# Edge pass: a third projection bank in PSUM, with the logit tile rehoused beside the window sums

A Trainium2 kernel in raw Bass, reviewed for correctness before it was run.

## The reference

~~~python
import numpy as np
import jax
import jax.numpy as jnp
def _softmax(x, axis=-1):
    return jax.nn.softmax(x, axis=axis)
def _gelu(x):
    return jax.nn.gelu(x, approximate=True)
def _silu(x):
    return jax.nn.silu(x)
def _sigmoid(x):
    return jax.nn.sigmoid(x)
def _layernorm(x, axis=-1, eps=1e-05):
    m = jnp.mean(x, axis=axis, keepdims=True)
    v = jnp.var(x, axis=axis, keepdims=True)
    return (x - m) / jnp.sqrt(v + eps)
def _scatter_add(tgt, idx, src, axis=0):
    return tgt.at[idx].add(src)
def _segment_sum(src, seg, n):
    return jax.ops.segment_sum(src, seg, n)
kernel_name = 'mk_gnn_resnorm_d2_gnn_r32_fd6e8e'
def setup_inputs(seed: int=0):
    np.random.seed(seed)
    _w = jnp.asarray
    def _rec_inputs():
        import jax
        import jax.numpy as jnp
        _gk = jax.random.key(seed)
        x = -0.0005121 + 1.001 * jax.random.normal(jax.random.fold_in(_gk, 1), (3125, 64), jnp.float32)
        src = jax.random.randint(jax.random.fold_in(_gk, 2), (100000,), 0, 3125, jnp.int32)
        dst = jax.random.randint(jax.random.fold_in(_gk, 3), (100000,), 0, 3125, jnp.int32)
        _o = jnp.argsort(dst, stable=True)
        src = src[_o]
        dst = dst[_o]
        return (x, src, dst)
    x, src, dst = _rec_inputs()
    def _L0_gnn_setup():
        import jax, jax.numpy as jnp
        import numpy as np
        NEG_SLOPE = 0.2
        def gatv2_layer(x, src, dst, Wl, Wr, att, bias, n_nodes, heads):
            N, Din = x.shape
            Dh = Wl.shape[1] // heads
            xl = (x @ Wl).reshape(N, heads, Dh)
            xr = (x @ Wr).reshape(N, heads, Dh)
            e = jax.nn.leaky_relu(xl[src] + xr[dst], NEG_SLOPE)
            logits = jnp.einsum('ehd,hd->eh', e, att)
            m = jax.ops.segment_max(logits, dst, num_segments=n_nodes)
            a = jnp.exp(logits - m[dst])
            denom = jax.ops.segment_sum(a, dst, num_segments=n_nodes)
            alpha = a / denom[dst]
            out = jax.ops.segment_sum(alpha[:, :, None] * xl[src], dst, num_segments=n_nodes)
            return out.mean(axis=1) + bias
        key = jax.random.key(seed)
        ks = jax.random.split(key, 12)
        N, E, D, H1, H2 = (50000, 25000, 64, 8, 4)
        x = jax.random.normal(ks[0], (N, D), dtype=jnp.float32)
        edge_index = jax.random.randint(ks[1], (2, E), 0, N, dtype=jnp.int64)
        s = 1.0 / np.sqrt(D)
        W1l = jax.random.normal(ks[2], (D, H1 * D), dtype=jnp.float32) * s
        W1r = jax.random.normal(ks[3], (D, H1 * D), dtype=jnp.float32) * s
        att1 = jax.random.normal(ks[4], (H1, D), dtype=jnp.float32) * s
        b1 = jnp.zeros((D,), dtype=jnp.float32)
        W2l = jax.random.normal(ks[5], (D, H2 * D), dtype=jnp.float32) * s
        W2r = jax.random.normal(ks[6], (D, H2 * D), dtype=jnp.float32) * s
        att2 = jax.random.normal(ks[7], (H2, D), dtype=jnp.float32) * s
        b2 = jnp.zeros((D,), dtype=jnp.float32)
        return {'x': x, 'edge_index': edge_index, 'W1l': W1l, 'W1r': W1r, 'att1': att1, 'b1': b1, 'W2l': W2l, 'W2r': W2r, 'att2': att2, 'b2': b2}
    _L0_gnn_all = _L0_gnn_setup()
    _L0_gnn_in = {k: v for k, v in _L0_gnn_all.items() if k in ('W1l', 'W1r', 'att1', 'b1', 'W2l', 'W2r', 'att2', 'b2')}
    del _L0_gnn_all
    def _L1_gnn_setup():
        import jax, jax.numpy as jnp
        import numpy as np
        N = 3125
        E = 50000
        IN, HID, OUT = (64, 256, 64)
        key = jax.random.key(seed)
        ks = jax.random.split(key, 8)
        x = jax.random.normal(ks[0], (N, IN), dtype=jnp.float32)
        edge_index = jax.random.randint(ks[1], (2, E), 0, N, dtype=jnp.int64)
        def lin(k, fan_in, fan_out):
            bound = 1.0 / np.sqrt(fan_in)
            kw, kb = jax.random.split(k)
            W = jax.random.uniform(kw, (fan_in, fan_out), minval=-bound, maxval=bound, dtype=jnp.float32)
            b = jax.random.uniform(kb, (fan_out,), minval=-bound, maxval=bound, dtype=jnp.float32)
            return (W, b)
        W1, b1 = lin(ks[2], IN, HID)
        W2, b2 = lin(ks[3], HID, HID)
        W3, b3 = lin(ks[4], HID, OUT)
        return {'x': x, 'edge_index': edge_index, 'W1': W1, 'b1': b1, 'W2': W2, 'b2': b2, 'W3': W3, 'b3': b3}
    _L1_gnn_all = _L1_gnn_setup()
    _L1_gnn_in = {k: v for k, v in _L1_gnn_all.items() if k in ('W1', 'b1', 'W2', 'b2', 'W3', 'b3')}
    del _L1_gnn_all
    return {'x': x, 'src': src, 'dst': dst, 'L0_gnn_W1l': _L0_gnn_in['W1l'], 'L0_gnn_W1r': _L0_gnn_in['W1r'], 'L0_gnn_att1': _L0_gnn_in['att1'], 'L0_gnn_b1': _L0_gnn_in['b1'], 'L0_gnn_W2l': _L0_gnn_in['W2l'], 'L0_gnn_W2r': _L0_gnn_in['W2r'], 'L0_gnn_att2': _L0_gnn_in['att2'], 'L0_gnn_b2': _L0_gnn_in['b2'], 'L1_gnn_W1': _L1_gnn_in['W1'], 'L1_gnn_b1': _L1_gnn_in['b1'], 'L1_gnn_W2': _L1_gnn_in['W2'], 'L1_gnn_b2': _L1_gnn_in['b2'], 'L1_gnn_W3': _L1_gnn_in['W3'], 'L1_gnn_b3': _L1_gnn_in['b3']}
def reference(x, src, dst, L0_gnn_W1l, L0_gnn_W1r, L0_gnn_att1, L0_gnn_b1, L0_gnn_W2l, L0_gnn_W2r, L0_gnn_att2, L0_gnn_b2, L1_gnn_W1, L1_gnn_b1, L1_gnn_W2, L1_gnn_b2, L1_gnn_W3, L1_gnn_b3):
    import jax
    import jax.numpy as jnp
    def _L0_gnn_ref(x, edge_index, W1l, W1r, att1, b1, W2l, W2r, att2, b2):
        import jax, jax.numpy as jnp
        import numpy as np
        NEG_SLOPE = 0.2
        def gatv2_layer(x, src, dst, Wl, Wr, att, bias, n_nodes, heads):
            N, Din = x.shape
            Dh = Wl.shape[1] // heads
            xl = (x @ Wl).reshape(N, heads, Dh)
            xr = (x @ Wr).reshape(N, heads, Dh)
            e = jax.nn.leaky_relu(xl[src] + xr[dst], NEG_SLOPE)
            logits = jnp.einsum('ehd,hd->eh', e, att)
            m = jax.ops.segment_max(logits, dst, num_segments=n_nodes)
            a = jnp.exp(logits - m[dst])
            denom = jax.ops.segment_sum(a, dst, num_segments=n_nodes)
            alpha = a / denom[dst]
            out = jax.ops.segment_sum(alpha[:, :, None] * xl[src], dst, num_segments=n_nodes)
            return out.mean(axis=1) + bias
        N = x.shape[0]
        loops = jnp.arange(N, dtype=edge_index.dtype)
        src = jnp.concatenate([edge_index[0], loops])
        dst = jnp.concatenate([edge_index[1], loops])
        h = gatv2_layer(x, src, dst, W1l, W1r, att1, b1, N, 8)
        h = jax.nn.relu(h)
        h = gatv2_layer(h, src, dst, W2l, W2r, att2, b2, N, 4)
        return h
    def _L1_gnn_ref(x, edge_index, W1, b1, W2, b2, W3, b3):
        import jax, jax.numpy as jnp
        import numpy as np
        N = 3125
        E = 50000
        IN, HID, OUT = (64, 256, 64)
        src, dst = (edge_index[0], edge_index[1])
        agg = jax.ops.segment_sum(x[src], dst, num_segments=x.shape[0])
        h = x + agg
        h = jax.nn.relu(h @ W1 + b1)
        h = jax.nn.relu(h @ W2 + b2)
        return h @ W3 + b3
    edge_index = jnp.stack([src, dst])
    x = _layernorm(x + _L0_gnn_ref(x, edge_index, L0_gnn_W1l, L0_gnn_W1r, L0_gnn_att1, L0_gnn_b1, L0_gnn_W2l, L0_gnn_W2r, L0_gnn_att2, L0_gnn_b2), axis=-1)
    x = _layernorm(x + _L1_gnn_ref(x, edge_index, L1_gnn_W1, L1_gnn_b1, L1_gnn_W2, L1_gnn_b2, L1_gnn_W3, L1_gnn_b3), axis=-1)
    return x
_drawn_inputs = setup_inputs
def setup_inputs(seed=0):
    import zlib
    import numpy as np
    out = dict(_drawn_inputs(seed))
    spreads = {'L0_gnn_b1': (0.0, 0.1), 'L0_gnn_b2': (0.0, 0.1)}
    factors = {'L0_gnn_W1r': 64.0,
     'L0_gnn_W2r': 64.0,
     'L0_gnn_att2': 64.0,
     'L1_gnn_b1': 5.012,
     'L1_gnn_b2': 4.003}
    for name, (base, spread) in spreads.items():
        noise = np.random.default_rng([zlib.crc32(name.encode()), seed]).standard_normal(out[name].shape)
        drawn = base * np.exp(spread * noise) if base else spread * noise
        out[name] = jnp.asarray(drawn.astype(out[name].dtype))
    for name, factor in factors.items():
        out[name] = (out[name] * factor).astype(out[name].dtype)
    return out
~~~

## The kernel before

This version passed the check below.

Parts that the change does not touch are left out, as marked.

~~~python
from contextlib import ExitStack
import concourse.bass as bass
from concourse import mybir
F32 = mybir.dt.float32
BF16 = mybir.dt.bfloat16
F16 = mybir.dt.float16
I32 = mybir.dt.int32
ALU = mybir.AluOpType
ACT = mybir.ActivationFunctionType
AX = mybir.AxisListType
N, D, E = 3125, 64, 100000
HID = 256
SLOPE = 0.2
EPS = 1e-5
T = 125
G = E // T
WN = 32
NW = -(-N // WN)
Q = 4
R = 3
U = -(-(G + NW - 1) // (Q * R)) * R
UT = U * Q
SLOTS = UT * T
QT = Q * T
NT = N // T
TG = 5
BG = 3
BLK = 100
NB = UT // BLK
GQ, GR = 4, 4
GU = G // GQ
KT = G // BLK
CH = 120
BIG = 1.5e38
FAR = 1e4
XW = D + 1
PAD = NW * WN
NQ = 5
CU = Q * NQ
NCH = UT // CU
SL = NQ * T
S3 = 3 * D
EN = 8
EW = -(-N // EN)
TURNS = 64
GATHERED = 42
GR_U = 16
PU = Q * GATHERED
EU = GR_U * TURNS
SR = 8
HU = 4
RW = 128
BU = GR_U * SR
EB = EU // BU
KEYS = NT * EN
PB = -(-PU // BLK)
assert PU + EU >= G + EW - 1 and GR_U * EN == 128 and EW <= Q * NW
TR = 64
TF = 16
NF = G // TF
RF = TR // TF
XR = 6
LR = 8
SERVED = (1, 3)
FETCHED = (2, 4)
# ... lines 66 to 121 left out
def sbuf(nc, ctx, name, shape, dt=F32):
    return ctx.enter_context(nc.sbuf_tensor(name, shape, dt))
def psum(nc, ctx, name, shape=(128, 512)):
    return ctx.enter_context(nc.psum_tensor(name, list(shape), F32))
def semaphore(nc, k, name):
    if name not in k.sems:
        k.sems[name] = (k.ctx if name.startswith(("L", "st_")) else k.passes).enter_context(nc.semaphore(name))
# ... lines 129 to 147 left out
def build_staircase(nc, k, a, ctx0, x0):
# ... lines 149 to 160 left out
    with ExitStack() as ctx:
# ... lines 162 to 218 left out
        last_u = sbuf(nc, ctx, "last_u", [1, NF], I32)
        ps = [psum(nc, ctx, f"ps_setup{i}") for i in range(6)]
        s = {n: k.setup.enter_context(nc.semaphore("st_" + n)) for n in (
            "load", "iota", "ident0", "ident", "dve", "dve2", "dve3", "store", "transposed", "pad",
            "load2", "sides", "last", "upto2", "node", "keys", "lim", "x_pad", "dloc", "dl0", "row0", "pre", "pre_dma", "below0", "below", "load3", "src_f", "src_turned", "units", "unit_store")}
        k.setup_sems = dict(s)
        s["gather"] = semaphore(nc, k, "st_gather")
        gather2 = [semaphore(nc, k, f"st_gather2_{g}") for g in range(NT // TG)]
# ... lines 227 to 282 left out
        with nc.Block() as block:
# ... lines 284 to 337 left out
            def _(act):
                act.activation(sgf[:], sg[:], ACT.Copy).then_inc(s["src_f"], 1)
                for t in range(NT):
                    if t:
                        act.wait_ge(s["sides"], t)
                    act.activation(side[:], last_all[:], ACT.Sign, bias=node_half[:, t:t + 1], scale=-1.0,
                                   accum_out=tiles_upto[:, t:t + 1]).then_inc(s["sides"], 1)
                act.wait_ge(s["sides"], NT)
        with nc.Block() as block:
# ... lines 347 to 417 left out
            def _(act):
                for t in range(NT):
                    if t % TG == 0:
                        act.wait_ge(gather2[t // TG], 16 * TG)
                    if t:
                        act.wait_ge(s["upto2"], t)
                    act.activation(side2[:], dst_of[:, t, :], ACT.Sign, bias=node_half[:, t:t + 1], scale=-1.0,
                                   accum_out=edges_upto[:, t:t + 1]).then_inc(s["upto2"], 1)
            @block.tensor
# ... lines 427 to 507 left out
def rows_there(sp, lay, c):
    sp.wait_ge(lay.ld_r[c.slot(XR)], c.uses(XR) * 16 * CU)
    sp.sem_inc(lay.copied, 1)
def load_rows(k, sp, lay, c):
    places = listed(sp, lay, c, 1, (TR - 1) * D)
    sp.wait_ge(lay.fetched_to, counts(sp, f"{lay.nm}need{c.number}_", lay.lists[c.slot(LR)][0:1, 2, CU - 1:CU])[0])
    for n, at in enumerate(places):
        sp.dma_start(lay.xs[c.slot(XR)][:, n, 0:D], lay.tiles[:, bass.ds(at, D)]).then_inc(lay.ld_r[c.slot(XR)], 16)
def serve(k, sp, lay, c):
    sp.wait_ge(lay.ld_w[c.slot(2)], c.uses(2) * 16)
# ... lines 518 to 523 left out
def prepare_layer(nc, k, ctx, lay):
    H = lay.H
    C = H * D // 128
    FR = 128 // H
    HV = WN * H // 128
    lay.C, lay.FR, lay.HV = C, FR, HV
    lay.w_abs = sbuf(nc, ctx, lay.nm + "w_abs", [128, C * 128])
    lay.w_lin = sbuf(nc, ctx, lay.nm + "w_lin", [128, 128 // Q])
    lay.sign = sbuf(nc, ctx, lay.nm + "sign", [128, C])
# ... lines 533 to 535 left out
    lay.head_of = sbuf(nc, ctx, lay.nm + "head_of", [128, HV * 128])
    lay.xs = [sbuf(nc, ctx, f"{lay.nm}e_xs{r}", [T, CU, XW]) for r in range(XR)]
    lay.tiles = sbuf(nc, ctx, lay.nm + "e_tiles", [T, TR * D])
    lay.gath = [semaphore(nc, k, f"{lay.nm}e_gath{r}") for r in range(RF)]
    lay.fetched_to = semaphore(nc, k, lay.nm + "e_fetched_to")
    lay.copied = semaphore(nc, k, lay.nm + "e_copied")
    lay.freed = semaphore(nc, k, lay.nm + "e_freed")
    lay.xw = sbuf(nc, ctx, lay.nm + "e_xw", [3 * WN, 128 + (NW - 1) * D], BF16)
    lay.lists = [sbuf(nc, ctx, f"{lay.nm}e_lists{r}", [1, 3, CU], I32) for r in range(LR)]
    lay.ld_r = [semaphore(nc, k, f"{lay.nm}e_ld_r{r}") for r in range(XR)]
    lay.ld_x = semaphore(nc, k, lay.nm + "e_ld_x")
    lay.listed = semaphore(nc, k, lay.nm + "e_listed")
    lay.ld_w = [semaphore(nc, k, f"{lay.nm}e_ld_w{r}") for r in range(2)]
    lay.node_of = sbuf(nc, ctx, lay.nm + "node_of", [128, HV * 128])
    with ExitStack() as tmp:
# ... lines 551 to 570 left out
        rel = sbuf(nc, tmp, lay.nm + "rel", [T, 2, H * D])
        ps_t = [psum(nc, tmp, f"{lay.nm}ps_t{i}") for i in range(2)]
        ps_z = [psum(nc, tmp, f"{lay.nm}ps_z{i}") for i in range(2)]
        ps_l = psum(nc, tmp, lay.nm + "ps_l")
        s = {n: semaphore(nc, k, "p_" + n) for n in (
            "load", "dve", "iota", "xx", "xT", "xT_copied", "z", "relu", "used", "lin", "part", "rest", "x3", "ones")}
        with nc.Block() as block:
            @block.sync
# ... lines 579 to 596 left out
            def _(pool):
# ... lines 598 to 601 left out
                pool.iota(head_i[:], [[1, HV], [0, WN], [HV, H // HV]], base=0, channel_multiplier=0).then_inc(s["iota"], 1)
                for r in range(XR):
                    pool.memset(lay.xs[r][:, :, D:XW], 1.0).then_inc(s["ones"], 1)
                pool.memset(lay.xw[:, 0:128 - D], 0.0).then_inc(s["ones"], 1)
                pool.wait_ge(s["ones"], XR + 1)
                fetch_tiles(k, pool, lay, 0, 2)
            @block.vector
            def _(dve):
# ... lines 610 to 618 left out
                for c in range(C):
                    f = slice(c * FR, (c + 1) * FR)
                    link(dve.tensor_tensor(lay.w_abs[:, c * 128:(c + 1) * 128].rearrange("p (h r) -> p h r", h=H),
                                           w_raw[:].rearrange("p (h d) -> p h d", h=H)[:, :, f],
                                           att_abs[:].rearrange("p (h d) -> p h d", h=H)[:, :, f], ALU.mult))
                link(dve.memset(lay.w_lin[:], 0.0))
                link(dve.tensor_tensor(w_att[:], w_raw[:], att_row[:], ALU.mult))
                link(dve.tensor_reduce(lay.w_lin[:, 0:H], w_att[:].rearrange("p (h d) -> p h d", h=H), AX.X, ALU.add))
                link(dve.tensor_scalar(lay.w_lin[:, 0:H], lay.w_lin[:, 0:H], SLOPE, None, ALU.mult))
                for c in range(C):
                    f = slice(c * FR, (c + 1) * FR)
# ... lines 630 to 667 left out
                dve.tensor_tensor(lay.self_logit[:].rearrange("p t h -> p (t h)"),
                                  lay.self_logit[:].rearrange("p t h -> p (t h)"),
                                  ps_l[0:T, 0:NT * H], ALU.add).then_inc(s["used"], 1)
            @block.tensor
            def _(pe):
                def turn(t):
                    if t >= 2:
                        pe.wait_ge(s["xT_copied"], t - 1)
                    pe.transpose(ps_t[t % 2][:, 0:T], xx[:, t, :], k.ident[0:T, 0:T]).then_inc(s["xT"], 1)
                pe.wait_ge(s["dve"], 1)
                pe.wait_ge(s["xx"], 1)
                turn(0)
                for t in range(NT):
                    if t + 1 < NT:
                        turn(t + 1)
                    pe.wait_ge(s["xT_copied"], t + 1)
                    if t == 0:
                        pe.wait_ge(s["dve"], C + 7)
                    if t >= 2:
                        pe.wait_ge(s["relu"], t - 1)
                    pe.matmul(ps_z[t % 2][0:T, 0:H * D], xxT[t % 3][:], lay.w_abs[:],
                              start=True, stop=True).then_inc(s["z"], 1)
                    pe.matmul(ps_l[0:T, t * H:(t + 1) * H], xxT[t % 3][:], lay.w_lin[:, 0:H],
                              start=True, stop=True).then_inc(s["lin"], 1)
            @block.scalar
            def _(act):
                def copy_xT(t):
                    act.wait_ge(s["xT"], t + 1)
                    if t >= 3:
                        act.wait_ge(s["lin"], t - 2)
                    act.activation(xxT[t % 3][:], ps_t[t % 2][:, 0:T], ACT.Copy).then_inc(s["xT_copied"], 1)
                act.activation(x3[:, :, 0, :], lay.x_node[:], ACT.Copy).then_inc(s["part"], 1)
                act.activation(xx[:, :, D:2 * D], lay.x_node[:], ACT.Copy).then_inc(s["xx"], 1)
                act.wait_ge(s["rest"], 1)
                act.activation(x3[:, :, 1, :], rest[:], ACT.Copy).then_inc(s["part"], 1)
                copy_xT(0)
                for t in range(NT):
                    if t + 1 < NT:
                        copy_xT(t + 1)
                    act.wait_ge(s["z"], t + 1)
                    if t >= 2:
                        act.wait_ge(s["used"], 2 * t - 2)
                    act.activation(rel[:, t % 2, :], ps_z[t % 2][0:T, 0:H * D], ACT.Relu,
                                   scale=1.0 - SLOPE).then_inc(s["relu"], 1)
def edge_pass(nc, k, lay):
    H, C, HV = lay.H, lay.C, lay.HV
    SLACK = lay.slack
    HL = H // HV
    ZR = 2
    NE = 3 * C
    VX = HV * XW
    LAST = NCH + 4
    SCALE = 2 * 128
    with ExitStack() as ctx:
        ph, nm = "e_", lay.nm + "e_"
        dlb = [sbuf(nc, ctx, f"{nm}dlb{r}", [3 * WN, CU * T], BF16) for r in range(SLACK)]
        oht = [sbuf(nc, ctx, f"{nm}oht{r}", [3 * WN, CU * T], BF16) for r in range(2)]
        ohc = [sbuf(nc, ctx, f"{nm}ohc{r}", [T, CU, WN]) for r in range(2)]
        row = [sbuf(nc, ctx, f"{nm}row{r}", [128, CU + 1]) for r in range(2)]
        both = [sbuf(nc, ctx, f"{nm}lim{r}", [128, 2, SL + 1]) for r in range(SLACK)]
        lim = [both[r][:, 0, :] for r in range(SLACK)]
        pre = [both[r][:, 1, 0:SL] for r in range(SLACK)]
        xT = [sbuf(nc, ctx, f"{nm}xT{r}", [128, QT]) for r in range(5)]
        rl = [sbuf(nc, ctx, f"{nm}rl{r}", [128, QT]) for r in range(NE)]
        f = [sbuf(nc, ctx, f"{nm}f{r}", [128, QT]) for r in range(3)]
        lg = [sbuf(nc, ctx, f"{nm}lg{r}", [128, SL]) for r in range(3)]
        fw = sbuf(nc, ctx, nm + "fw", [128, SL])
        mx = [sbuf(nc, ctx, f"{nm}mx{r}", [128, SL]) for r in range(2)]
        cin = [sbuf(nc, ctx, f"{nm}cin{r}", [128, 1]) for r in range(2)]
        fall = sbuf(nc, ctx, nm + "fall", [128, 2])
        falls = [sbuf(nc, ctx, f"{nm}falls{r}", [128, Q]) for r in range(2)]
        where = [sbuf(nc, ctx, f"{nm}where{r}", [128, HV * 128]) for r in range(2)]
        scl = [sbuf(nc, ctx, f"{nm}scl{r}", [128, HV, Q]) for r in range(2)]
        keep = [sbuf(nc, ctx, f"{nm}keep{r}", [128, HV, Q]) for r in range(2)]
        me = [sbuf(nc, ctx, f"{nm}me{r}", [T, CU, H]) for r in range(2)]
        ae = [sbuf(nc, ctx, f"{nm}ae{r}", [T, CU, H]) for r in range(2)]
        p = [sbuf(nc, ctx, f"{nm}p{r}", [T, NQ, HV, WN, HL])[:] for r in range(3 if lay.norm else 2)]
        if not lay.norm:
            p.append(lay.next_node[:].rearrange("p t d -> p (t d)")[:, 0:NQ * WN * H].rearrange(
                "p (i v n h) -> p i v n h", i=NQ, v=HV, n=WN))
        acc = [sbuf(nc, ctx, f"{nm}acc{r}", [128, Q, VX]) for r in range(NQ)]
        ps_x = [psum(nc, ctx, f"{nm}ps_x{r}") for r in range(2)]
        ps_z = [psum(nc, ctx, f"{nm}ps_z{r}") for r in range(ZR)]
        ps_l = psum(nc, ctx, nm + "ps_l")
        ps_t = psum(nc, ctx, nm + "ps_t")
        ps_v = [psum(nc, ctx, f"{nm}ps_v{r}") for r in range(2)]
        s = {n: semaphore(nc, k, ph + n) for n in (
            "init", "x_ready", "xT_ready", "z_ready", "relu_done", "combined",
            "logit_ready", "logit_copied", "oht_ready", "ohc_ready", "row_ready", "scan", "less", "falls_ready", "exp", "turned",
            "left", "keep_ready", "p_ready", "v_ready", "chain")}
        xs, xw, ld_x, ld_r = lay.xs, lay.xw, lay.ld_x, lay.ld_r
        ld_d = [semaphore(nc, k, f"{ph}ld_d{r}") for r in range(SLACK)]
        ld_l = [semaphore(nc, k, f"{ph}ld_l{r}") for r in range(SLACK)]
        m_store = [semaphore(nc, k, f"{ph}m_store{r}") for r in range(2)]
        v_store = [semaphore(nc, k, f"{ph}v_store{r}") for r in range(NQ)]
        lay.max_in = semaphore(nc, k, lay.nm + "max_in")
        GB = 16 * CU
        LIM = 1 if lay.norm else 2
        INITS = 2 + SLACK
        SCANS = Q + 6
        LEFT = 5
        def four(tile, cols):
            return tile[0:T, 0:cols * 128].rearrange("p (i j x) -> p j i x", j=Q, x=128 // Q)[:, :, :, 0:H]
        def units(tile, i0, i1):
            return tile[:].rearrange("p (j i) h -> p j i h", i=NQ)[:, :, i0:i1, :]
        with nc.Block() as block:
            @block.gpsimd
            def _(pool):
                fetch_tiles(k, pool, lay, lay.fetched, NF)
                for r in range(2):
                    pool.wait_ge(m_store[r], 16 * ((NCH + 1 - r) // 2))
                for i in range(NT):
                    pool.indirect_dma_start(lay.node_max[:, i, :], None, lay.max_d,
                                            bass.IndirectOffsetOnAxis(k.max_idx[:, i:i + 1], 0)).then_inc(lay.max_in, 16)
            @block.sync
            def _(sp):
                sp.wait_ge(s["init"], INITS)
                def limits(c):
                    r = c.slot(SLACK)
                    if c.after(SLACK):
                        sp.wait_ge(s["falls_ready"], c.val(1, 1 - SLACK))
                    for j in range(Q):
                        at = c.val(CU * T, j * SL)
                        sp.dma_start(both[r][32 * j:32 * j + H, :, 0:SL],
                                     bass.AP(k.lim_d.tensor, at, [[0, H], [SLOTS, 2], [1, SL]])).then_inc(ld_l[r], 16)
                def body(c, q):
                    if q:
                        return
                    r = c.slot(SLACK)
                    if c.there():
                        if c.after(SLACK):
                            sp.wait_ge(s["oht_ready"], c.val(1, 1 - SLACK))
                        sp.dma_start(dlb[r][:], bass.AP(k.dloc_d.tensor, c.val(CU * T), [[0, 3 * WN], [1, CU * T]])).then_inc(ld_d[r], 16)
                    b = c.back(LIM)
                    if c.after(LIM) and b.there():
                        limits(b)
                    if c.there() and c.after(lay.served):
                        if c.after(XR):
                            sp.wait_ge(s["v_ready"], c.val(CU, CU * (1 - XR)))
                        serve(k, sp, lay, c)
                    b = c.back(4)
                    if c.after(4) and b.there():
                        sp.wait_ge(s["left"], b.val(LEFT, 2))
                        sp.dma_start(bass.AP(lay.max_d.tensor, b.val(CU * H), [[UT * H, T], [1, CU * H]]),
                                     me[b.slot(2)][:].rearrange("p u h -> p (u h)")).then_inc(m_store[b.slot(2)], 16)
                chunks(sp, LAST, body)
                for r in range(2):
                    sp.wait_ge(m_store[r], 16 * ((NCH + 1 - r) // 2))
            @block.tensor
            def _(pe):
                def turn(c, q, blocks):
                    r = c.slot(XR)
                    if q == 0:
                        pe.wait_ge(ld_r[r], c.uses(XR) * GB)
                        pe.wait_ge(s["oht_ready"], c.val(1, 1))
                    if c.after(1) or q >= 2:
                        pe.wait_ge(s["xT_ready"], c.val(NQ, q - 1))
                    ps = ps_x[(c.slot(2) * NQ + q) % 2]
                    for j in range(Q):
                        n = j * NQ + q
                        pe.matmul(ps[:, j * T:(j + 1) * T], xw[:, bass.ds(blocks[n], 128)],
                                  oht[c.slot(2)][:, n * T:(n + 1) * T], start=True, stop=True)
                    for j in range(Q):
                        n = j * NQ + q
                        ins = pe.transpose(ps[0:D, j * T:(j + 1) * T], xs[r][:, n, 0:D], k.ident[0:T, 0:T])
                    ins.then_inc(s["x_ready"], 1)
                def window_blocks(c):
                    pe.wait_ge(lay.listed, c.val(1, 1))
                    return listed(pe, lay, c, 0, (NW - 1) * D)
                def project(c, q, part):
                    g = c.slot(XR) * NQ + q
                    if part == 0:
                        pe.wait_ge(s["xT_ready"], c.val(NQ, q + 1))
                    if c.after(1) or C * q + part >= ZR:
                        pe.wait_ge(s["relu_done"], c.val(NQ * C, q * C + part - ZR + 1))
                    pe.matmul(ps_z[part % ZR][:, 0:QT], lay.w_abs[:, part * 128:(part + 1) * 128], xT[q][:],
                              start=True, stop=True).then_inc(s["z_ready"], 1)
                def reduce(c, q):
                    g = c.slot(XR) * NQ + q
                    if c.after(1) or q:
                        pe.wait_ge(s["logit_copied"], c.val(NQ, q))
                    pe.wait_ge(s["combined"], c.val(NQ * (C - 1), (q + 1) * (C - 1)))
                    for j in range(Q):
                        pe.matmul(ps_l[32 * j:32 * j + 32, 0:T], lay.w_lin[:],
                                  xT[q][:, j * T:(j + 1) * T], start=True, stop=False)
                    for j in range(Q):
                        ins = pe.matmul(ps_l[32 * j:32 * j + 32, 0:T], lay.sign_sum[:],
                                        f[g % 3][:, j * T:(j + 1) * T], start=False, stop=True)
                    ins.then_inc(s["logit_ready"], 1)
                def maxima_out(c):
                    if c.after(1):
                        pe.wait_ge(s["left"], c.val(LEFT))
                    pe.wait_ge(s["less"], c.val(1, 1))
                    for i in range(4):
                        ins = pe.transpose(ps_t[0:T, i * 128:(i + 1) * 128], mx[c.slot(2)][:, i * T:(i + 1) * T], k.ident[:])
                    ins.then_inc(s["turned"], 1)
                def fifth_out(c):
                    pe.wait_ge(s["left"], c.val(LEFT, 1))
                    pe.wait_ge(s["exp"], c.val(1, 1))
                    pe.wait_ge(s["falls_ready"], c.val(1, 1))
                    pe.transpose(ps_t[0:T, 0:128], mx[c.slot(2)][:, 4 * T:SL], k.ident[:])
                    pe.transpose(ps_t[0:T, 128:256], lg[c.slot(3)][:, 4 * T:SL], k.ident[:])
                    for v in range(HV):
                        ins = pe.matmul(ps_t[:, SCALE + v * Q:SCALE + (v + 1) * Q], where[c.slot(2)][:, v * 128:(v + 1) * 128],
                                        falls[c.slot(2)][:], start=True, stop=True)
                    ins.then_inc(s["turned"], 1)
                def weights_out(c):
                    pe.wait_ge(s["left"], c.val(LEFT, 4))
                    for i in range(4):
                        ins = pe.transpose(ps_t[0:T, i * 128:(i + 1) * 128], lg[c.slot(3)][:, i * T:(i + 1) * T], k.ident[:])
                    ins.then_inc(s["turned"], 1)
                def sums(c, q, n):
                    u = Q * q + n
                    st = c.slot(XR) * Q + u // NQ
                    if u % NQ == 0:
                        pe.wait_ge(s["p_ready"], c.val(Q, u // NQ + 1))
                    if n % 2 == 0 and (c.after(1) or u >= 4):
                        pe.wait_ge(s["chain"], c.val(CU, u - 2))
                    for v in range(HV):
                        for half in range(2):
                            ins = pe.matmul(ps_v[u // 2 % 2][64 * half:64 * half + 64, u % 2 * VX + v * XW:u % 2 * VX + (v + 1) * XW],
                                            p[st % 3][:, u % NQ, v, WN // 2 * half:WN // 2 * (half + 1), :].rearrange("e n h -> e (n h)"),
                                            xs[c.slot(XR)][:, u, :], start=True, stop=True)
                    if n % 2:
                        ins.then_inc(s["v_ready"], 2)
                pe.wait_ge(s["init"], INITS)
                blocks = []
                def body(c, q):
                    if c.there():
                        turn(c, q, blocks)
                    zc, zq = lag(c, q, 1)
                    bc, bq = lag(c, q, 15)
                    rc, rq = lag(c, q, 3)
                    if c.after(3) and bc.there():
                        for n in range(Q):
                            sums(bc, bq, n)
                    if (c.after(1) or q >= 1) and zc.there():
                        for part in range(C):
                            project(zc, zq, part)
                    if q == NQ - 1 and c.back(-1).there():
                        blocks[:] = window_blocks(c.back(-1))
                    if (c.after(1) or q >= 3) and rc.there():
                        reduce(rc, rq)
                    b = c.back(2)
                    if c.after(2) and b.there():
                        if q == 0:
                            maxima_out(b)
                        if q == 1:
                            fifth_out(b)
                        if q == 2:
                            weights_out(b)
                pe.wait_ge(lay.ld_x, 16)
                blocks[:] = window_blocks(fixed(0))
                chunks(pe, LAST, body)
            @block.scalar
            def _(act):
                def copy_xT(c, q):
                    act.wait_ge(s["x_ready"], c.val(NQ, q + 1))
                    if c.after(1):
                        act.wait_ge(s["logit_ready"], c.val(NQ, q - 4))
                    act.activation(xT[q][:], ps_x[(c.slot(2) * NQ + q) % 2][:, 0:QT], ACT.Copy).then_inc(s["xT_ready"], 1)
                def relu(c, q, part):
                    n = (c.slot(XR) * NQ + q) * C + part
                    act.wait_ge(s["z_ready"], c.val(NQ * C, q * C + part + 1))
                    if part == 0 and (c.after(1) or q >= 3):
                        act.wait_ge(s["combined"], c.val(NQ * (C - 1), (C - 1) * (q - 2)))
                    act.activation(rl[n % NE][:], ps_z[part % ZR][:, 0:QT], ACT.Relu, scale=1.0 - SLOPE).then_inc(s["relu_done"], 1)
                def copy_logit(c, q):
                    g = c.slot(XR) * NQ + q
                    act.wait_ge(s["logit_ready"], c.val(NQ, q + 1))
                    if q == 0 and c.after(3):
                        act.wait_ge(s["turned"], c.val(3, -6))
                    act.activation(lg[c.slot(3)][:, q * T:(q + 1) * T], ps_l[:, 0:T],
                                   ACT.Copy).then_inc(s["logit_copied"], 1)
                def exponentials(c):
                    act.wait_ge(s["less"], c.val(1, 1))
                    act.activation(lg[c.slot(3)][:], lg[c.slot(3)][:], ACT.Exp).then_inc(s["exp"], 1)
                def leave_maxima(c):
                    act.wait_ge(s["turned"], c.val(3, 1))
                    if c.after(2):
                        act.wait_ge(m_store[c.slot(2)], c.uses(2, 0) * 16)
                    act.activation(units(me[c.slot(2)], 0, 4), four(ps_t, 4), ACT.Copy).then_inc(s["left"], 1)
                def leave_fifth(c):
                    act.wait_ge(s["turned"], c.val(3, 2))
                    if c.after(2):
                        act.wait_ge(s["p_ready"], c.val(Q, -Q))
                        act.wait_ge(s["keep_ready"], c.val(1, -1))
                    fifth = ps_t[0:T, 0:256].rearrange("p (b j x) -> p b j x", b=2, j=Q)
                    act.activation(units(me[c.slot(2)], 4, 5)[:, :, 0, :], fifth[:, 0, :, 0:H], ACT.Copy).then_inc(s["left"], 1)
                    act.activation(units(ae[c.slot(2)], 4, 5)[:, :, 0, :], fifth[:, 1, :, 0:H], ACT.Copy).then_inc(s["left"], 1)
                    act.activation(scl[c.slot(2)][:].rearrange("p v j -> p (v j)"), ps_t[:, SCALE:SCALE + HV * Q],
                                   ACT.Exp).then_inc(s["left"], 1)
                def leave_weights(c):
                    act.wait_ge(s["turned"], c.val(3, 3))
                    act.activation(units(ae[c.slot(2)], 0, 4), four(ps_t, 4), ACT.Copy).then_inc(s["left"], 1)
                def store(c, q):
                    act.wait_ge(s["chain"], c.val(CU, Q * (q + 1)))
                    act.dma_start(bass.AP(lay.v_d.tensor, c.val(CU * WN * H * XW, q * Q * WN * H * XW),
                                          [[VX, 128], [WN * H * XW, Q], [1, VX]]), acc[q][:]).then_inc(v_store[q], 16)
                act.wait_ge(s["init"], INITS)
                def body(c, q):
                    lc, lq = lag(c, q, 4)
                    if (c.after(1) or q >= 4) and lc.there():
                        copy_logit(lc, lq)
                    b = c.back(2)
                    if c.after(2) and b.there():
                        if q == 1:
                            leave_maxima(b)
                        if q == 2:
                            leave_fifth(b)
                        if q == 3:
                            leave_weights(b)
# ... lines 980 to 994 left out
            def _(dve):
# ... lines 996 to 1009 left out
                def combine(c, q, part):
                    g = c.slot(XR) * NQ + q
                    dve.wait_ge(s["relu_done"], c.val(NQ * C, C * q + part + 1))
                    if part == 1 and (c.after(1) or q >= 3):
                        dve.wait_ge(s["logit_ready"], c.val(NQ, q - 2))
                    if part > 1:
                        dve.wait_ge(s["combined"], c.val(NQ * (C - 1), (C - 1) * q + part - 1))
                    dve.scalar_tensor_tensor(out=f[g % 3][:], in0=rl[(C * g + part) % NE][:], scalar=lay.sign[:, part:part + 1],
                                             in1=rl[(C * g) % NE][:] if part == 1 else f[g % 3][:],
                                             op0=ALU.mult, op1=ALU.add).then_inc(s["combined"], 1)
                def scan_done(c, n):
# ... lines 1021 to 1068 left out
                def weigh(c, j):
                    n = c.slot(XR) * Q + j
                    if j == 0:
                        dve.wait_ge(s["left"], c.val(LEFT, LEFT))
# ... lines 1073 to 1080 left out
                def run(c, q, n):
# ... lines 1082 to 1092 left out
                    if u % NQ:
                        ins = dve.scalar_tensor_tensor(out=to, in0=prev, scalar=row[c.slot(2)][:, u:u + 1],
                                                       in1=ps_v[u // 2 % 2][:, u % 2 * VX:(u % 2 + 1) * VX], op0=ALU.mult, op1=ALU.add)
                    else:
                        for v in range(HV):
                            x = slice(v * XW, (v + 1) * XW)
                            ins = dve.scalar_tensor_tensor(out=to[:, x], in0=prev[:, x], scalar=keep[c.slot(2)][:, v, u // NQ:u // NQ + 1],
                                                           in1=ps_v[u // 2 % 2][:, u % 2 * VX + v * XW:u % 2 * VX + (v + 1) * XW],
                                                           op0=ALU.mult, op1=ALU.add)
                    ins.then_inc(s["chain"], 1)
# ... lines 1103 to 1150 left out
def merge_nodes(nc, k, lay, finish):
    H = lay.H
    CK = H // 2
    with ExitStack() as tmp:
# ... lines 1155 to 1166 left out
        o = sbuf(nc, tmp, nm + "o", [T, NT, D])
        ps_t = [psum(nc, tmp, f"{nm}ps_t{i}") for i in range(2)]
        ps_o = [psum(nc, tmp, f"{nm}ps_o{i}") for i in range(2)]
        ps_b = [psum(nc, tmp, f"{nm}ps_b{i}") for i in range(2)]
        ps_c = psum(nc, tmp, nm + "ps_c")
        ps_s = psum(nc, tmp, nm + "ps_s")
        s = {n: semaphore(nc, k, ph + n) for n in (
            "load", "coef", "weighted", "exp", "agg", "turned", "copied", "proj", "mean", "back", "out", "fin", "finb", "store")}
        gather = [semaphore(nc, k, f"{nm}gather{g}") for g in range(NT // TG)]
        with nc.Block() as block:
# ... lines 1177 to 1234 left out
            def _(act):
# ... lines 1236 to 1240 left out
                def mean(t):
# ... lines 1242 to 1244 left out
                    act.activation(oT[t % 2][:], ps_o[t % 2][0:D, 0:T], ACT.Identity, bias=bias[:, 0:1],
                                   scale=1.0 / H).then_inc(s["mean"], 1)
                act.wait_ge(s["load"], 48)
                exponentials()
# ... lines 1249 to 1324 left out
def count_tables(nc, k, a, tab, lay):
    nm = "t_"
    winhot, row_of, key_of, rows_n, keys_n, wins_n, unit = tab.winhot, tab.row_of, tab.key_of, tab.rows_n, tab.keys_n, tab.wins_n, tab.unit
    s = {n: semaphore(nc, k, nm + n) for n in ("iota", "load", "before", "dve", "split", "picked")}
    with ExitStack() as ctx:
# ... lines 1330 to 1358 left out
        HALF = EU // 2
        ps = [psum(nc, ctx, f"{nm}ps_pick{i}") for i in range(6)]
        ps_n = psum(nc, ctx, nm + "ps_n")
        with nc.Block() as block:
            @block.sync
# ... lines 1364 to 1451 left out
def neighbour_sums(nc, k, tab, table, x_node):
    PAIRS = GR_U // 2
    HR, KR, CR, PQ = 3, 10, 3, 4
    W4 = WN * D // Q
    AT = [0, 0, 0, 5, 9, 13, 17, 21, NT]
    winhot, row_of, key_of, rows_n, keys_n, wins_n, unit = tab.winhot, tab.row_of, tab.key_of, tab.rows_n, tab.keys_n, tab.wins_n, tab.unit
    with ExitStack() as octx:
# ... lines 1459 to 1461 left out
        s = {n: semaphore(nc, k, nm + n) for n in (
# ... lines 1463 to 1480 left out
        with ExitStack() as ctx:
# ... lines 1482 to 1490 left out
            agg = sbuf(nc, ctx, nm + "agg", [NW, WN * D])
            ps_c = [psum(nc, ctx, f"{nm}ps_c{r}") for r in range(2)]
            ps_s = psum(nc, ctx, nm + "ps_s")
            ps_p = psum(nc, ctx, nm + "ps_p")
            ps_w = [psum(nc, ctx, f"{nm}ps_w{r}") for r in range(Q)]
            gath = [semaphore(nc, k, f"{nm}gath{r}") for r in range(PQ)]
            stored = [semaphore(nc, k, f"{nm}stored{r}") for r in range(SR)]
            p_stored = [semaphore(nc, k, f"{nm}p_stored{r}") for r in range(PQ)]
            blk_in = [semaphore(nc, k, f"{nm}blk_in{r}") for r in range(2)]
            load = [semaphore(nc, k, f"{nm}load{b}") for b in range(PB)]
            GB = 16 * Q
# ... lines 1502 to 1669 left out
def dense_layers(nc, k, a, out, x_node):
    KC = HID // 128
    BW = 500
    with ExitStack() as tmp:
# ... lines 1674 to 1687 left out
        mean, var, std = (sbuf(nc, tmp, nm + n, [T, NT]) for n in ("mean", "var", "std"))
        ps_t = [psum(nc, tmp, f"{nm}ps_t{i}") for i in range(2)]
        ps = [psum(nc, tmp, f"{nm}ps{i}") for i in range(4)]
        ps_o = [psum(nc, tmp, f"{nm}ps_o{i}") for i in range(2)]
        s = {n: semaphore(nc, k, nm + n) for n in (
            "load", "agg", "added", "turned", "copied", "product", "relu", "mm3", "out", "fin", "finb", "store")}
        blocks = [(n0, min(BW, N - n0)) for n0 in range(0, N, BW)]
        NBK = len(blocks)
        steps = [(1, 0)] + [st for b in range(1, NBK) for st in ((1, b), (2, b - 1))] + [(2, NBK - 1)]
        relus = lambda layer, b: KC * (steps.index((layer, b)) + 1)
        with nc.Block() as block:
# ... lines 1699 to 1775 left out
            def _(act):
                act.wait_ge(s["load"], 96)
                n = 0
                for layer, b in steps:
                    n0, w = blocks[b]
                    h, bias = (h1, b1) if layer == 1 else (h2, b2)
                    for c in range(KC):
                        act.wait_ge(s["product"], n + 1)
                        act.activation(h[:, c, n0:n0 + w], ps[n % 4][:, 0:w], ACT.Relu,
                                       bias=bias[:, c:c + 1]).then_inc(s["relu"], 1)
                        n += 1
# ... lines 1787 to 1790 left out
def build(nc, a, out):
# ... lines 1792 to 1794 left out
    def dram(name, shape, dt=F32):
        return nc.dram_tensor(name, shape, dt, kind="Internal").ap()
# ... lines 1797 to 1857 left out
_INS = ["x", "src", "dst", "L0_gnn_W1l", "L0_gnn_W1r", "L0_gnn_att1", "L0_gnn_b1", "L0_gnn_W2l", "L0_gnn_W2r",
        "L0_gnn_att2", "L0_gnn_b2", "L1_gnn_W1", "L1_gnn_b1", "L1_gnn_W2", "L1_gnn_b2", "L1_gnn_W3", "L1_gnn_b3"]
def kernel(**inputs):
# ... lines 1861 to 1866 left out
    for name in _INS:
        arr = np.ascontiguousarray(inputs[name])
        arrays[f"in_{name}_dram"] = arr
        args[name] = nc.dram_tensor(f"in_{name}_dram", arr.shape, _mybir.dt.from_np(arr.dtype),
                                    kind="ExternalInput").ap()
    out = nc.dram_tensor("out_dram", (N, D), _mybir.dt.float32, kind="ExternalOutput").ap()
# ... lines 1873 to 1876 left out
~~~

## The change

The edge pass gives the attention projection three PSUM banks instead of two, so that the tensor engine can run further ahead of the scalar engine's ReLU. All eight banks are already taken, so the logit tile `ps_l` gives up its own bank and moves into the unused columns behind the two window-sum units in `ps_v[0]`. Producer and consumer both index the projection ring by a running part number, so that a ring of three stays in step across steps and chunks.

~~~diff
--- before.py
+++ after.py
@@ -712,9 +712,9 @@
 def edge_pass(nc, k, lay):
     H, C, HV = lay.H, lay.C, lay.HV
     SLACK = lay.slack
     HL = H // HV
-    ZR = 2
+    ZR = 3
     NE = 3 * C
     VX = HV * XW
     LAST = NCH + 4
     SCALE = 2 * 128
@@ -747,11 +747,11 @@
                 "p (i v n h) -> p i v n h", i=NQ, v=HV, n=WN))
         acc = [sbuf(nc, ctx, f"{nm}acc{r}", [128, Q, VX]) for r in range(NQ)]
         ps_x = [psum(nc, ctx, f"{nm}ps_x{r}") for r in range(2)]
         ps_z = [psum(nc, ctx, f"{nm}ps_z{r}") for r in range(ZR)]
-        ps_l = psum(nc, ctx, nm + "ps_l")
         ps_t = psum(nc, ctx, nm + "ps_t")
         ps_v = [psum(nc, ctx, f"{nm}ps_v{r}") for r in range(2)]
+        ps_l = ps_v[0][:, 2 * VX:2 * VX + T]
         s = {n: semaphore(nc, k, ph + n) for n in (
             "init", "x_ready", "xT_ready", "z_ready", "relu_done", "combined",
             "logit_ready", "logit_copied", "oht_ready", "ohc_ready", "row_ready", "scan", "less", "falls_ready", "exp", "turned",
             "left", "keep_ready", "p_ready", "v_ready", "chain")}
@@ -839,9 +839,10 @@
                     if part == 0:
                         pe.wait_ge(s["xT_ready"], c.val(NQ, q + 1))
                     if c.after(1) or C * q + part >= ZR:
                         pe.wait_ge(s["relu_done"], c.val(NQ * C, q * C + part - ZR + 1))
-                    pe.matmul(ps_z[part % ZR][:, 0:QT], lay.w_abs[:, part * 128:(part + 1) * 128], xT[q][:],
+                    z = (c.slot(XR) * NQ + q) * C + part
+                    pe.matmul(ps_z[z % ZR][:, 0:QT], lay.w_abs[:, part * 128:(part + 1) * 128], xT[q][:],
                               start=True, stop=True).then_inc(s["z_ready"], 1)
                 def reduce(c, q):
                     g = c.slot(XR) * NQ + q
                     if c.after(1) or q:
@@ -930,9 +931,9 @@
                     n = (c.slot(XR) * NQ + q) * C + part
                     act.wait_ge(s["z_ready"], c.val(NQ * C, q * C + part + 1))
                     if part == 0 and (c.after(1) or q >= 3):
                         act.wait_ge(s["combined"], c.val(NQ * (C - 1), (C - 1) * (q - 2)))
-                    act.activation(rl[n % NE][:], ps_z[part % ZR][:, 0:QT], ACT.Relu, scale=1.0 - SLOPE).then_inc(s["relu_done"], 1)
+                    act.activation(rl[n % NE][:], ps_z[n % ZR][:, 0:QT], ACT.Relu, scale=1.0 - SLOPE).then_inc(s["relu_done"], 1)
                 def copy_logit(c, q):
                     g = c.slot(XR) * NQ + q
                     act.wait_ge(s["logit_ready"], c.val(NQ, q + 1))
                     if q == 0 and c.after(3):
~~~

## The check

The check is the build for the chip, then a run in the instruction-level simulator with its race detector on. The run must end, and the outputs must be finite and agree with the reference within bounds. The ways it can end:

A. it passes
B. a data race: two accesses to the same memory (SBUF, PSUM or DRAM) that nothing orders, a PSUM bank conflict among them
C. a semaphore race: a wait that different increments can meet, or an increment or clear that is not ordered with a wait and can change what the wait sees
D. deadlock or hang: instructions wait on each other for ever, whether the build finds the cycle, the simulator stops, or the run times out
E. NaN or inf turns up in an output or on the way
F. wrong values: finite, but they differ from the reference by more than the check allows
G. a read of memory that was never written or still holds another tile's data, or an access out of bounds
H. the build refuses the kernel: no space, an operand or instruction that the hardware rules do not allow, or a check of the builder such as low-precision accumulation
I. the chip stops the program with an error

## The review, before the run

**Space.** `ps_x` 2, `ps_z` 3, `ps_t` 1 and `ps_v` 2 make eight banks. With H=8, VX=130 and `ps_l` takes columns 260 to 385. With H=4, VX=65 and it takes 130 to 255. Both stay below 512 and clear of the sums, which end at `2*VX`. Slicing a slice is already done for `p` and `both`. The build should accept this.

**Projection ring.** Writer and reader use the same number, `(c.slot(XR)*NQ+q)*C+part`. It wraps after 6·5·4=120 or 6·5·2=60, both multiples of 3, so the bank sequence does not jump. Global part G waits for `relu_done` ≥ G−2, which means the ReLU of G−3 has finished, the last user of that bank. The guard `C*q+part >= ZR` skips exactly the first three. Safe.

**Semaphores and progress.** No increment or wait was added. The only altered wait, on `relu_done`, became weaker, so no new cycle can form.

**Accumulation bits.** `reduce` opens a group in each of the four quadrants with `start=True` and closes each with `start=False, stop=True`. No `sums` matmul lies between them in PE order. The `start=True` of `sums` clears bits across the bank, but only before or after a complete group, and the logit data stays. Values should be right. Every logit cell is written before `copy_logit` reads it.

**The `ps_v[0]` bank (least trust).** Three engines now use this one bank:
- PE writes the sums and the logits.
- ACT reads the logits in `copy_logit`.
- DVE reads the sums in `run`.

The Trainium skill's PSUM page says two engines on one bank and quadrant collide even at disjoint columns, and that the guard must be by bank. The old waits protect columns only.

*ACT read against PE write.* Number the steps s = 5c+q. At step 14 PE runs `reduce` for step 11 and raises `logit_ready` to 12. ACT then does `ps_l[:, 0:T]` under `act.wait_ge(s["logit_ready"], ...)`.

PE goes on to step 15. `turn` waits for `ld_r`, `oht_ready` and `xT_ready` ≥ 14, so for the copy of step 13. Then `sums` for chunk 0 writes units 0 and 1 into `ps_v[0]`, waiting only for `p_ready`; the `chain` wait is skipped for u<4. Neither chain of waits passes through `copy_logit` of step 11, which comes later in ACT's stream at lag 4.

On PE, `logit_copied` is waited on only in `reduce`, which follows `sums` in the body. The matmul into `ps_v[0]` and the ACT read of `ps_v[0]` are therefore unordered. The sums of units 0 and 1 cover all 128 partitions through the two 64-partition halves, so every quadrant is shared. The pattern repeats each step while sums and logits are both running. Later the `chain` wait orders PE behind DVE only.

*DVE read against PE write.* After `v_ready` for units 4q and 4q+1, DVE may start `run` on `ps_v[0]`. In the same step PE's `reduce` writes the logit columns. It waits for `logit_copied` and `combined`, neither of which names `chain`. DVE's body is not shown, so its order might cover part of this, but no wait states it.

*ACT read against DVE read.* Nothing orders these two either.

Before the change `ps_l` had its own bank guarded both ways by `logit_ready` and `logit_copied`. `ps_v` alternated by pairs, with `chain` awaited before a bank was refilled. Both were exclusive by bank, and the visible `ps_t` hand-overs still are.

**What would save it.** Byte ranges never overlap. A detector that compares only addresses would see nothing, and the numbers would be correct. That is the one route to a pass.

Chances: A 19%, B 74%, C 1%, D 1%, E 0.5%, F 2%, G 0.5%, H 1%, I 1%.

Forecast: B

## The result

The version failed with a data race.

~~~text
PsumBankConflict: PSUM bank conflict (core 0): Activation READ(L1_e_ps_v0) and the earlier PE WRITE(L1_e_ps_v0) both use PSUM bank 6, partitions 0-31, and nothing orders them: the earlier instruction is PE instruction #391 and engine Activation is only synchronized with PE instructions through #378. Two engines may not access one 2048-byte PSUM bank within the same 32-partition quadrant at the same time, reads included and whether or not their bytes overlap (here partitions 0-63 on PE and 0-127 on Activation): the bank is one single-ported RAM per partition and the hardware does not arbitrate. On trn2 the NEFF runs to completion and NRT reports TRAINIUM_NC_ERROR_TYPE_PSUM_COLLISION (NRT_EXEC_COMPLETED_WITH_ERR, code 1004), a colliding read can return corrupted data and a colliding Activation or DVE write is mostly dropped; measured for every pairing of a PE write, an Activation read or write and a DVE read or write in one block, clean across quadrants and across banks. Order the two with a semaphore wait, or put them on different banks. (neuron-cc's scheduler fences such pairs, in a pass concourse does not run; Tile serializes the accesses to each PSUM bank.)
Prior Instruction I-10219 :  PE Matmult out=[dt.float32@L1_e_ps_v0_set+130:[[512, 64], [1, 65]]] in=[dt.float32@L1_e_xs0_set+65:[[1300, 125], [1, 65]], dt.float32@L1_e_p0_set+256:[[1280, 125], [1, 64]]] start_tensor_calc=True stop_tensor_calc=True tile_size=(128, 64) tile_position=(0, 0) 
Current Instruction I-24851 : ACT Activation wait:S[e_logit_ready]>=12 out=[dt.float32@L1_e_lg2_set+125:[[625, 128], [1, 125]]] in=[dt.float32@L1_e_ps_v0_set+260:[[512, 128], [1, 125]], 0, 1, 0] func=ActivationFunctionType.Copy  update:S[e_logit_copied]++1
~~~

## The repair

A later version passed the same check. Against the failing version:

~~~diff
--- before.py
+++ after.py
@@ -707,19 +707,19 @@
                     act.wait_ge(s["z"], t + 1)
                     if t >= 2:
                         act.wait_ge(s["used"], 2 * t - 2)
                     act.activation(rel[:, t % 2, :], ps_z[t % 2][0:T, 0:H * D], ACT.Relu,
                                    scale=1.0 - SLOPE).then_inc(s["relu"], 1)
 def edge_pass(nc, k, lay):
     H, C, HV = lay.H, lay.C, lay.HV
     SLACK = lay.slack
     HL = H // HV
-    ZR = 3
+    ZR = 2
     NE = 3 * C
     VX = HV * XW
     LAST = NCH + 4
     SCALE = 2 * 128
     with ExitStack() as ctx:
         ph, nm = "e_", lay.nm + "e_"
         dlb = [sbuf(nc, ctx, f"{nm}dlb{r}", [3 * WN, CU * T], BF16) for r in range(SLACK)]
         oht = [sbuf(nc, ctx, f"{nm}oht{r}", [3 * WN, CU * T], BF16) for r in range(2)]
         ohc = [sbuf(nc, ctx, f"{nm}ohc{r}", [T, CU, WN]) for r in range(2)]
@@ -742,21 +742,21 @@
         me = [sbuf(nc, ctx, f"{nm}me{r}", [T, CU, H]) for r in range(2)]
         ae = [sbuf(nc, ctx, f"{nm}ae{r}", [T, CU, H]) for r in range(2)]
         p = [sbuf(nc, ctx, f"{nm}p{r}", [T, NQ, HV, WN, HL])[:] for r in range(3 if lay.norm else 2)]
         if not lay.norm:
             p.append(lay.next_node[:].rearrange("p t d -> p (t d)")[:, 0:NQ * WN * H].rearrange(
                 "p (i v n h) -> p i v n h", i=NQ, v=HV, n=WN))
         acc = [sbuf(nc, ctx, f"{nm}acc{r}", [128, Q, VX]) for r in range(NQ)]
         ps_x = [psum(nc, ctx, f"{nm}ps_x{r}") for r in range(2)]
         ps_z = [psum(nc, ctx, f"{nm}ps_z{r}") for r in range(ZR)]
+        ps_l = psum(nc, ctx, nm + "ps_l")
         ps_t = psum(nc, ctx, nm + "ps_t")
         ps_v = [psum(nc, ctx, f"{nm}ps_v{r}") for r in range(2)]
-        ps_l = ps_v[0][:, 2 * VX:2 * VX + T]
         s = {n: semaphore(nc, k, ph + n) for n in (
             "init", "x_ready", "xT_ready", "z_ready", "relu_done", "combined",
             "logit_ready", "logit_copied", "oht_ready", "ohc_ready", "row_ready", "scan", "less", "falls_ready", "exp", "turned",
             "left", "keep_ready", "p_ready", "v_ready", "chain")}
         xs, xw, ld_x, ld_r = lay.xs, lay.xw, lay.ld_x, lay.ld_r
         ld_d = [semaphore(nc, k, f"{ph}ld_d{r}") for r in range(SLACK)]
         ld_l = [semaphore(nc, k, f"{ph}ld_l{r}") for r in range(SLACK)]
         m_store = [semaphore(nc, k, f"{ph}m_store{r}") for r in range(2)]
         v_store = [semaphore(nc, k, f"{ph}v_store{r}") for r in range(NQ)]
@@ -834,20 +834,19 @@
                 def window_blocks(c):
                     pe.wait_ge(lay.listed, c.val(1, 1))
                     return listed(pe, lay, c, 0, (NW - 1) * D)
                 def project(c, q, part):
                     g = c.slot(XR) * NQ + q
                     if part == 0:
                         pe.wait_ge(s["xT_ready"], c.val(NQ, q + 1))
                     if c.after(1) or C * q + part >= ZR:
                         pe.wait_ge(s["relu_done"], c.val(NQ * C, q * C + part - ZR + 1))
-                    z = (c.slot(XR) * NQ + q) * C + part
-                    pe.matmul(ps_z[z % ZR][:, 0:QT], lay.w_abs[:, part * 128:(part + 1) * 128], xT[q][:],
+                    pe.matmul(ps_z[part % ZR][:, 0:QT], lay.w_abs[:, part * 128:(part + 1) * 128], xT[q][:],
                               start=True, stop=True).then_inc(s["z_ready"], 1)
                 def reduce(c, q):
                     g = c.slot(XR) * NQ + q
                     if c.after(1) or q:
                         pe.wait_ge(s["logit_copied"], c.val(NQ, q))
                     pe.wait_ge(s["combined"], c.val(NQ * (C - 1), (q + 1) * (C - 1)))
                     for j in range(Q):
                         pe.matmul(ps_l[32 * j:32 * j + 32, 0:T], lay.w_lin[:],
                                   xT[q][:, j * T:(j + 1) * T], start=True, stop=False)
@@ -893,24 +892,25 @@
                         ins.then_inc(s["v_ready"], 2)
                 pe.wait_ge(s["init"], INITS)
                 blocks = []
                 def body(c, q):
                     if c.there():
                         turn(c, q, blocks)
                     zc, zq = lag(c, q, 1)
                     bc, bq = lag(c, q, 15)
                     rc, rq = lag(c, q, 3)
-                    if c.after(3) and bc.there():
-                        for n in range(Q):
-                            sums(bc, bq, n)
-                    if (c.after(1) or q >= 1) and zc.there():
-                        for part in range(C):
-                            project(zc, zq, part)
+                    for half in range(2):
+                        if c.after(3) and bc.there():
+                            sums(bc, bq, 2 * half)
+                            sums(bc, bq, 2 * half + 1)
+                        if (c.after(1) or q >= 1) and zc.there():
+                            for part in range(C // 2 * half, C // 2 * (half + 1)):
+                                project(zc, zq, part)
                     if q == NQ - 1 and c.back(-1).there():
                         blocks[:] = window_blocks(c.back(-1))
                     if (c.after(1) or q >= 3) and rc.there():
                         reduce(rc, rq)
                     b = c.back(2)
                     if c.after(2) and b.there():
                         if q == 0:
                             maxima_out(b)
                         if q == 1:
@@ -926,19 +926,19 @@
                     act.wait_ge(s["x_ready"], c.val(NQ, q + 1))
                     if c.after(1):
                         act.wait_ge(s["logit_ready"], c.val(NQ, q - 4))
                     act.activation(xT[q][:], ps_x[(c.slot(2) * NQ + q) % 2][:, 0:QT], ACT.Copy).then_inc(s["xT_ready"], 1)
                 def relu(c, q, part):
                     n = (c.slot(XR) * NQ + q) * C + part
                     act.wait_ge(s["z_ready"], c.val(NQ * C, q * C + part + 1))
                     if part == 0 and (c.after(1) or q >= 3):
                         act.wait_ge(s["combined"], c.val(NQ * (C - 1), (C - 1) * (q - 2)))
-                    act.activation(rl[n % NE][:], ps_z[n % ZR][:, 0:QT], ACT.Relu, scale=1.0 - SLOPE).then_inc(s["relu_done"], 1)
+                    act.activation(rl[n % NE][:], ps_z[part % ZR][:, 0:QT], ACT.Relu, scale=1.0 - SLOPE).then_inc(s["relu_done"], 1)
                 def copy_logit(c, q):
                     g = c.slot(XR) * NQ + q
                     act.wait_ge(s["logit_ready"], c.val(NQ, q + 1))
                     if q == 0 and c.after(3):
                         act.wait_ge(s["turned"], c.val(3, -6))
                     act.activation(lg[c.slot(3)][:, q * T:(q + 1) * T], ps_l[:, 0:T],
                                    ACT.Copy).then_inc(s["logit_copied"], 1)
                 def exponentials(c):
                     act.wait_ge(s["less"], c.val(1, 1))
~~~

## Which parts matter

Each of these was run through the same check:

- the repair without its part at lines 843 to 844 (from `z = (c.slot(XR) * NQ + q) * C + part`) of the failing version: passed the check
- the repair without its part at lines 902 to 907 (from `if c.after(3) and bc.there():`) of the failing version: passed the check
- the repair without its part at lines 935 to 935 (from `act.activation(rl[n % NE][:], ps_z[n % ZR][:, 0:QT], ACT.Relu, scale=1`) of the failing version: passed the check
- only the part of the repair at lines 751 to 753 (from `ps_t = psum(nc, ctx, nm + "ps_t")`) of the failing version: was refused by the build ("AssertionError: ran out of PSUM while allocating tensor L1_e_ps_v1 (dt.float32[128, 512]) /   line 1874, in kernel: build(nc, args, out) /   line 1852, in build: edge_pass(nc, k, lay)")
- only the part of the repair at lines 843 to 844 (from `z = (c.slot(XR) * NQ + q) * C + part`) of the failing version: failed with a data race ("PsumBankConflict: PSUM bank conflict (core 0): Activation READ(L1_e_ps_z0) and the earlier PE WRITE(L1_e_ps_z0) both use PSUM bank 2, partitions 0-31, and nothing orders them: the earlier instruction is PE instruction #123 and engine Activation is only synchronized with PE instructions through #114. Two engines may not access one 2048-byte PSUM bank within the same 32-partition quadrant at the same time, reads included and whether or not their bytes overlap (here partitions 0-127 on PE and 0-127 on Activation): the bank is one single-ported RAM per parti")
- only the part of the repair at lines 935 to 935 (from `act.activation(rl[n % NE][:], ps_z[n % ZR][:, 0:QT], ACT.Relu, scale=1`) of the failing version: failed with a data race ("PsumBankConflict: PSUM bank conflict (core 0): Activation READ(L1_e_ps_z0) and the earlier PE WRITE(L1_e_ps_z0) both use PSUM bank 2, partitions 0-31, and nothing orders them: the earlier instruction is PE instruction #125 and engine Activation is only synchronized with PE instructions through #123. Two engines may not access one 2048-byte PSUM bank within the same 32-partition quadrant at the same time, reads included and whether or not their bytes overlap (here partitions 0-127 on PE and 0-127 on Activation): the bank is one single-ported RAM per parti")

## Why

The fault is `ps_l = ps_v[0][:, 2 * VX:2 * VX + T]`. It places the logits in the PSUM bank that holds half of the window sums. The columns are disjoint, but the bank now has PE, ACT and DVE as users, and the existing waits guard columns only.

**The two instructions.** The printed ACT instruction waits for `S[e_logit_ready]>=12` and writes `lg2` at column 125. In `copy_logit` that is chunk 2, q=1, which is step 11 when steps are numbered 5c+q. It reads from `ps_v0` column 260, which is `2 * VX` with VX=130.

The printed PE instruction writes `ps_v0` at column 130 on 64 partitions, from `xs0` at offset 65 and `p0` at offset 256. With H=8 that is unit 1 of chunk 0 in `sums`, v=0, half=0.

**The order of events.** PE's body runs `reduce` at lag 3, so the logits of step 11 are finished in PE's step 14. In step 15, PE runs `turn` and then `sums` for chunk 0.
- `turn` is 4 matmuls and 4 transposes.
- Unit 0 of `sums` is 4 matmuls.
- The next matmul is unit 1, v=0, half=0.

That makes 8+4+1 = 13 instructions after the last `reduce` matmul. It matches the message, in which ACT is synchronized through #378 and the conflicting write is #391.

ACT reads these logits at lag 4, in its own step 15. Its wait on `logit_ready` reaches only the `reduce`. In the other direction, PE waits for `logit_copied` only in `reduce`, which comes after `sums` in the body. For chunk 0 the `chain` wait is skipped for u<4. The increment of `p_ready` is not printed; it presumably comes from DVE's `weigh`, where the visible wait is on `left`, whose last increment for chunk 0 is made by `leave_weights` in ACT's step 13. No printed wait therefore orders the sums and the copy.

**What the repair does.** Two parts belong together:
- `ps_l = psum(nc, ctx, nm + "ps_l")` gives the logits their own bank again. There `logit_ready` and `logit_copied` order PE and ACT both ways.
- `ZR = 2` frees that bank. Applying the `ps_l` part alone was refused with "ran out of PSUM", because 2+3+1+1+2 makes nine banks.

This is a cure: the two accesses no longer share a bank. Its price is the third projection bank that the change set out to gain.

None of the other parts is needed by itself. The repair passed without the index change in `project`, without the one in `relu`, and without the split of `sums` and `project` into halves. With ZR=2 and an even C (4 or 2), `z % ZR`, `n % ZR` and `part % ZR` are the same number.

Under ZR=3 the two indices must agree. Reverting either one alone put PE and ACT out of step on the ring and failed with a bank conflict on `ps_z0`. Those runs show a new fault, not a fault of the failing version.

**Not settled.** The message names one pair. Whether DVE's reads of the sums also conflict with `reduce` or with `copy_logit` was not run. Keeping the shared bank with added waits was not run. `ZR = 2` alone, with the logits still in `ps_v[0]`, was not run either; it would leave the logits and the sums in one bank.

## On a chip

It could do harm on a chip: the Trainium skill's PSUM page measures a PE write against a ScalarE read in one bank and quadrant as `PSUM_COLLISION`, disjoint columns included, with status 1004 and mostly wrong data in the colliding read. The checker reports that nothing orders the two; whether the two accesses overlap in time on silicon was not run.

## The review in hindsight

The review was right, and it named the failing pair before the run: `copy_logit` of step 11 against `sums` of units 0 and 1 of chunk 0 in PE's step 15. The deciding step was to compare the lags (`reduce` at 3, `copy_logit` at 4) and then to see that on PE `logit_copied` "is waited on only in `reduce`, which follows `sums` in the body". It also judged by bank and not by column, and checked that the two 64-partition halves cover every quadrant.

There is one small gap. "Neither chain of waits passes through `copy_logit` of step 11" covers `p_ready` without tracing it. The visible wait of `weigh` on `left`, whose last increment for chunk 0 comes from `leave_weights` in ACT's step 13, supports the claim.

The 19% left for a pass rested on a detector that compares only addresses. The message shows that this one tracks whole banks by quadrant.

## What to carry to other kernels

When a PSUM tile moves into spare columns of another tile's bank, list every engine that touches the bank, and ask for a wait in each direction between every pair on a shared quadrant. Disjoint columns are no protection, and waits that were enough for two separate banks need not be enough for one. In a software pipeline, compare the lags: a consumer that runs one step behind its producer can meet the next step's write by another routine, which does not wait for it. When a ring's depth changes, writer and reader must use the same index, as the runs with only one of the two reverted showed.
